# A change to a kernel

A Trainium2 kernel in raw Bass for eight cores. Each change is traced through the code before it is run; then its result is given, and at the end why.

## The inputs

From the reference program:

~~~python
kernel_name = 'mk_seq_preln_d1_jaxref_1024_330d30'
def setup_inputs(seed: int = 0):
    np.random.seed(seed)
    _w = jnp.asarray
    def _L0_attn_setup():
        import jax, jax.numpy as jnp
        import numpy as np
        KEY_DIM = 64
        key = jax.random.key(seed)
        ks = jax.random.split(key, 5)
        B, N, D, H, K, V = (2, 2048, 1024, 16, 64, 64)
        scale = 0.02
        return {'x': jax.random.normal(ks[0], (B, N, D), dtype=jnp.float32), 'query_proj': jax.random.normal(ks[1], (H, K, D), dtype=jnp.float32) * scale, 'key_proj': jax.random.normal(ks[2], (D, K), dtype=jnp.float32) * scale, 'value_proj': jax.random.normal(ks[3], (D, V), dtype=jnp.float32) * scale, 'output_proj': jax.random.normal(ks[4], (D, H, V), dtype=jnp.float32) * scale}
    _L0_attn_in = _L0_attn_setup()
    def _L0_ffn_setup():
        import jax, jax.numpy as jnp
        import numpy as np
        D_MODEL = 1024
        M = 64
        INNER = 16
        key = jax.random.key(seed)
        ks = jax.random.split(key, 9)
        def init(k, shape, fan_in):
            bound = 1.0 / np.sqrt(fan_in)
            return jax.random.uniform(k, shape, jnp.float32, -bound, bound)
        x = jax.random.normal(ks[0], (16, 4096, D_MODEL), dtype=jnp.float32)
        Win = init(ks[1], (D_MODEL, M), D_MODEL)
        bin_ = init(ks[2], (M,), D_MODEL)
        W1 = init(ks[3], (M, INNER), 1)
        b1 = init(ks[4], (M, INNER), 1)
        W2 = init(ks[5], (M, INNER), INNER)
        b2 = init(ks[6], (M,), INNER)
        Wout = init(ks[7], (M, D_MODEL), M)
        bout = init(ks[8], (D_MODEL,), M)
        return {'x': x, 'Win': Win, 'bin_': bin_, 'W1': W1, 'b1': b1, 'W2': W2, 'b2': b2, 'Wout': Wout, 'bout': bout}
    _L0_ffn_in = _L0_ffn_setup()
    _d = {
        "L0_attn_x": _L0_attn_in["x"],
        "L0_attn_query_proj": _L0_attn_in["query_proj"],
        "L0_attn_key_proj": _L0_attn_in["key_proj"],
        "L0_attn_value_proj": _L0_attn_in["value_proj"],
        "L0_attn_output_proj": _L0_attn_in["output_proj"],
        "L0_ffn_Win": _L0_ffn_in["Win"],
        "L0_ffn_bin_": _L0_ffn_in["bin_"],
        "L0_ffn_W1": _L0_ffn_in["W1"],
        "L0_ffn_b1": _L0_ffn_in["b1"],
        "L0_ffn_W2": _L0_ffn_in["W2"],
        "L0_ffn_b2": _L0_ffn_in["b2"],
        "L0_ffn_Wout": _L0_ffn_in["Wout"],
        "L0_ffn_bout": _L0_ffn_in["bout"],
    }
    _x0 = _d["L0_attn_x"]
    _d["L0_attn_x"] = jax.random.normal(jax.random.fold_in(jax.random.key(seed), 1), (4, 4096, 1024), dtype=_x0.dtype)
    del _x0
    return _d
~~~

## The kernel

This version passes the check below. Parts that the changes do not touch are left out, as marked.

~~~python
import contextlib
import numpy as np
import ml_dtypes
import concourse.bass as bass
import concourse.mybir as mybir
from concourse.bass_utils import run_bass_kernel_spmd
from concourse.alu_op_type import AluOpType as ALU
F32 = mybir.dt.float32
BF16 = mybir.dt.bfloat16
AF = mybir.ActivationFunctionType
D = 1024
DCH = 8
NOWN = 2048
NFULL = 4096
NHP = 8
NK = 4
NTW = 512
NTILES = 32
NSLAB = 8
# ... lines 20 to 27 stand in the diff
for _k, _hp, _a, _b in SEGS:
    SEG_AT.append(SEG_AT[-1] + _b - _a)
NG = SEG_AT[-1]
SEG_OF = [s for s in range(len(SEGS)) for _ in range(SEG_AT[s + 1] - SEG_AT[s])]
LAST = NK - 1
GROUPS = [[4 * b + t for t in range(4)] for b in range(LAST)] + [[12, 13], [14, 15]]
GROUP_OF = {t: gi for gi, ts in enumerate(GROUPS) for t in ts}
def last_part(s):
    return SEGS[s][3] == 32
def queries_of(s):
# ... lines 38 to 79 stand in the diff
USES = phase_a_order() + later_order()
# ... lines 81 to 86 stand in the diff
    then_inc = matmul = transpose = tensor_copy = tensor_scalar = tensor_tensor = wait_ge
    scalar_tensor_tensor = bn_stats = bn_aggr = wait_ge
SLOT = 92
SCORES = 22
# ... lines 91 to 103 stand in the diff
    head = {"pe": next(pe), "dve": next(dve)}
    counts = {w: {} for w in ("pe_s", "pe_v", "pe", "dve_s", "dve_v", "dve")}
    def run(which, gen, where):
        counts[where][now[0]] = counts[where].get(now[0], 0) + 1
# ... lines 108 to 119 stand in the diff
    for g in range(-2, NG + 1):
        now[0] = g
        forced = 0
        if g + 2 < NG:
            s = SEG_OF[g + 2]
# ... lines 125 to 135 stand in the diff
        s = SEG_OF[g]
        halves = pv_at(s, g - SEG_AT[s])
        forced += force([("sev", USE_NO["V", (SEGS[s][2] + h // 2) // 4, 0] + 1) for h in halves], "_v")
        pe_lag = min(pe_lag + PIECE * forced, PE_LAG)
# ... lines 140 to 147 stand in the diff
            t += switch + PIECE
            switch = 0
        pe_lag = max(0, pe_lag + t - SLOT)
        room = SLOT + (0 if g + 1 in SEG_AT else DVE_LAG)
        while head["dve"] is not None and ok(head["dve"][0], 1) and dve_lag + head["dve"][1] <= room:
            dve_lag += head["dve"][1]
            run("dve", dve, "dve")
        dve_lag = max(0, dve_lag - SLOT)
    return counts
def build_nc():
    nc = bass.Bass("TRN2", target_bir_lowering=False)
    x_own = nc.dram_tensor("x_own", [NOWN, D], F32, kind="ExternalInput").ap()
    x_oth = nc.dram_tensor("x_oth", [NOWN, D], F32, kind="ExternalInput").ap()
    wq_d = nc.dram_tensor("wq", [NHP, 128, DCH * 128], F32, kind="ExternalInput").ap()
    wk_d = nc.dram_tensor("wk", [128, DCH * 64], F32, kind="ExternalInput").ap()
    wv_d = nc.dram_tensor("wv", [128, DCH * 64], F32, kind="ExternalInput").ap()
    wp_d = nc.dram_tensor("wp", [128, DCH * D], F32, kind="ExternalInput").ap()
    win_d = nc.dram_tensor("win2", [128, DCH * 128], F32, kind="ExternalInput").ap()
    wout_d = nc.dram_tensor("wout2", [128, D], F32, kind="ExternalInput").ap()
    w1p_d = nc.dram_tensor("w1p", [128, 8], F32, kind="ExternalInput").ap()
# ... lines 168 to 171 left out
    bout_d = nc.dram_tensor("boutbc", [128, D], F32, kind="ExternalInput").ap()
    ident_d = nc.dram_tensor("ident", [128, 128], BF16, kind="ExternalInput").ap()
    out_d = nc.dram_tensor("out", [NOWN, D], F32, kind="ExternalOutput").ap()
    xo_r = x_own.rearrange("(t p) d -> t p d", p=128)
    xt_r = x_oth.rearrange("(t p) d -> t p d", p=128)
    out_r = out_d.rearrange("(t p) d -> t p d", p=128)
    def xtile(i):
        return xo_r[i] if i < OTILES else xt_r[i - OTILES]
    st = contextlib.ExitStack()
    with st:
        def sbuf(name, shape, dt):
            return st.enter_context(nc.sbuf_tensor(name, shape, dt))
        def psum(name, shape):
            return st.enter_context(nc.psum_tensor(name, shape, F32))
        def sem(name):
            return st.enter_context(nc.semaphore("sem_" + name))
        wqb = sbuf("wqb", [128, NHP, DCH, 128], BF16)
        xtra = sbuf("xtra", [128, 4, D], F32)
        wpb = xtra[:, :, :].rearrange("p t d -> p (t d)").bitcast(BF16).rearrange("p (c d) -> p c d", d=D)
        wkb = sbuf("wkb", [128, DCH, 128], BF16)
        wvb = sbuf("wvb", [128, DCH, 64], BF16)
        winb = sbuf("winb", [128, DCH, 128], BF16)
        woutb = sbuf("woutb", [128, D], BF16)
        identb = sbuf("identb", [128, 128], BF16)
        boutbc = sbuf("boutbc_s", [128, D], F32)
        ones1 = sbuf("ones1", [1, 128], F32)
        w1p = sbuf("w1p_s", [128, 8], F32)
        b1p = sbuf("b1p_s", [128, 8], F32)
        b1adj = sbuf("b1adj", [128, 8], F32)
        w2p = sbuf("w2p_s", [128, 8], F32)
        bin2 = sbuf("bin2_s", [128, 1], F32)
        b2h = sbuf("b2h_s", [128, 1], F32)
        mhalf = sbuf("mhalf", [128, 1], F32)
        lnst = sbuf("lnst", [128, 4, 12], F32)
        lnmv = sbuf("lnmv", [128, 4, 2], F32)
        lnve = sbuf("lnve", [128, 4, 1], F32)
        rstd = sbuf("rstd", [128, 4, 1], F32)
        k2t = sbuf("k2t", [128, NFULL], BF16)
        vab = sbuf("vab", [128, 32, 65], BF16)
        r1t = sbuf("r1t", [128, 5, DCH, NTW], BF16)
        qt = sbuf("qt", [128, 2, NHP, NTW], BF16)
# ... lines 213 to 219 stand in the diff
        g2b = sbuf("g2b", [128, NTW], BF16)
        s2sb = sbuf("s2sb", [128, NTW], F32)[:, :]
        hz = [sbuf(f"hz{q}", [128, NTW], F32)[:, :] for q in range(2)]
        hr = [sbuf(f"hr{q}", [128, NTW], F32)[:, :] for q in range(2)]
        gacc = [sbuf(f"gacc{q}", [128, NTW], F32)[:, :] for q in range(2)]
        zt = [hz[0][:, 0:256], hz[0][:, 256:512], hz[1][:, 0:256], hz[1][:, 256:512]]
        warm = sbuf("warm", [128, 1], F32)
        r2t = r1t[:, 4]
        sps = [psum("spa", [128, 1024]), psum("spb", [128, 1024])]
        obk = psum("ob", [128, 1024])
        side = [psum("sda", [128, NTW]), psum("sdb", [128, NTW])]
        osum = obk[:, :].rearrange("p (h x) -> p h x", h=2)[:, :, 0:260]
        idl = sem("ident_load")
        small = sem("small_loads")
        xl = [sem(f"xload{q}") for q in range(4)]
        xtl = [sem(f"xtra_load{q}") for q in range(4)]
        wkl, wvl, wpl, winl, woutl = (sem(n + "_load") for n in ("wk", "wv", "wp", "win", "wout"))
        wql = [sem(f"wq_load{c}") for c in range(NHP)]
        boutl = sem("bout_load")
        ost = [sem(f"ostore{q}") for q in range(4)]
        pset = sem("pool_set")
        wset = sem("warm_set")
        veps = sem("var_eps")
        rsd = sem("rstd_set")
        bad = sem("bout_added")
        b1s = sem("b1adj_set")
        bns = sem("bn_stats")
        agg = sem("ln_aggr")
        nrm = sem("normed")
        sev = sem("side_evac")
        oev = sem("o_evac")
        rcp = sem("z_recip")
        onr = sem("o_normed")
# ... lines 253 to 268 left out
        smm = sem("s_mm")
        smd = sem("side_mm")
        wkd = sem("wk_doubled")
        ptr = sem("first_transposed")
        pta = sem("first_transposes_moved_act")
        ptv = sem("first_transposes_moved_dve")
        kmm = sem("first_k_mm")
        kev = sem("first_k_evac")
# ... lines 277 to 282 stand in the diff
            else:
                e.wait_ge(xl[li % 4], 16 * (li // 4 + (li < 4)))
        def xt(li):
            return xtra[:, li - 4, :] if 4 <= li < 8 else xbuf[:, li % 4, :]
        def wait_ev(e, n):
            if n >= 0:
                e.wait_ge(sev, n + 1)
        kbank = [sps[1][:, 512:640], obk[:, 0:128]]
        qbank = [obk[:, 512 + 128 * i:640 + 128 * i] for i in range(3)] + [sps[1][:, 0:128]]
        def pe_side(te, note):
# ... lines 293 to 312 stand in the diff
                        r = te.matmul(bank[:], wkb[:, j, :], r1t[:, slab_buf(a), j, :],
                                      start=(j == 0), stop=(j == DCH - 1))
                elif kind == "V":
                    yield [free]
                    if a == 0:
                        te.wait_ge(wvl, 16)
                    wait_ev(te, n - 2)
                    for sl in range(4):
                        if sl:
                            yield []
                        for j in range(DCH):
                            r = te.matmul(bank[:, sl * 64:(sl + 1) * 64],
# ... lines 325 to 331 stand in the diff
                    for j in range(DCH):
                        if j:
                            yield []
                        r = te.matmul(bank[:], wqb[:, b, j, :], r1t[:, a, j, :],
                                      start=(j == 0), stop=(j == DCH - 1))
                elif kind == "ot":
                    yield [free, ("onr", 8 * a + b + 1)]
                    wait_ev(te, n - 2)
                    te.wait_ge(onr, 8 * a + b + 1)
                    view = bank[:, :].bitcast(BF16)
                    for c in range(4):
                        r = te.transpose(view[:, c * 128:(c + 1) * 128], on[:, b % 2, c, :], identb[:])
# ... lines 344 to 355 stand in the diff
                        r = te.matmul(bank[:], ot[:, blk % 2, c, t * 128:(t + 1) * 128],
# ... lines 357 to 366 stand in the diff
                        w = 128 * len(GROUPS[a])
                        r = te.matmul(bank[:, 0:w], winb[:, j, :], r2t[:, j, 0:w],
                                      start=(j == 0), stop=(j == DCH - 1))
                else:
                    gi, t = GROUP_OF[a], a % 4
                    yield [free, ("g2c", gi + 1)]
                    if a == 0 and b == 0:
                        te.wait_ge(woutl, 16)
                    wait_ev(te, n - 2)
                    te.wait_ge(g2c, gi + 1)
                    r = te.matmul(bank[:], g2b[:, t * 128:(t + 1) * 128],
                                  woutb[:, b * 512:(b + 1) * 512], start=True, stop=True)
                r.then_inc(smd, 1)
                note("smd", n + 1)
        def pv_half(te, s, h):
            k, hp, a, b = SEGS[s]
            n = SEG_AT[s + 1] - SEG_AT[s]
            i, hd = h // 2, h % 2
            g = SEG_AT[s] + i
# ... lines 386 to 392 left out
        def ln_stats_a(v, li):
            q = li % 4
            wait_x(v, li)
            v.bn_stats(lnst[:, q, 0:6], xt(li)[:, 0:512])
        def ln_stats_b(v, li):
            q = li % 4
            v.bn_stats(lnst[:, q, 6:12], xt(li)[:, 512:1024]).then_inc(bns, 1)
            v.wait_ge(bns, li + 1)
            v.bn_aggr(lnmv[:, q, :], lnst[:, q, :]).then_inc(agg, 1)
        def ln_stats(v, li):
            ln_stats_a(v, li)
            ln_stats_b(v, li)
# ... lines 405 to 442 stand in the diff
                                  bank[:, 0:256].rearrange("p (m d) -> p m d", d=64)).then_inc(sev, 1)
# ... lines 444 to 467 stand in the diff
                else:
                    t = a % 4
                    xh = xbuf[:, t, b * 512:(b + 1) * 512]
                    v.tensor_tensor(xh, xh, bank[:], op=ALU.add).then_inc(sev, 1)
                    note("sev", n + 1)
                    yield [], 70
                    v.wait_ge(sev, n + 1)
                    if a == 0 and b == 0:
# ... lines 476 to 486 stand in the diff
                    v.wait_ge(sev, n + 1)
                    ln_stats_a(v, li)
# ... lines 489 to 500 stand in the diff
                    for p in range(8):
                        yield [], 60
                        z, hh = hz[p % 2][:, 0:w], hr[p % 2][:, 0:w]
                        ga, gb = gacc[p % 2][:, 0:w], gacc[(p + 1) % 2][:, 0:w]
                        v.tensor_scalar(z, s2sb[:, 0:w], w1p[:, p:p + 1], b1adj[:, p:p + 1],
                                        op0=ALU.mult, op1=ALU.add).then_inc(ffn, 1)
                        yield [], 60
                        v.wait_ge(ffn, f + 2 * p + 1)
                        v.tensor_scalar(hh, z, 0.0, w2p[:, p:p + 1], op0=ALU.max,
                                        op1=ALU.mult).then_inc(ffn, 1)
                        if p:
                            yield [], 75
                            v.wait_ge(ffn, f + 2 * p + 2)
                        if p == 1:
                            v.scalar_tensor_tensor(ga, hr[0][:, 0:w], b2h[:], hh, op0=ALU.add,
                                                   op1=ALU.add).then_inc(gac, 1)
                        elif 1 < p < 7:
                            v.wait_ge(gac, 6 * a + p - 1)
                            v.tensor_tensor(ga, gb, hh, op=ALU.add).then_inc(gac, 1)
                        elif p == 7:
                            v.wait_ge(gac, 6 * a + 6)
                            v.tensor_tensor(g2b[:, 0:w], gb, hh, op=ALU.add).then_inc(g2c, 1)
                    note("g2c", a + 1)
        counts = pace(pe_side, dve_side)
        def run(gen, n):
            for _ in range(n):
                next(gen, None)
        block = st.enter_context(nc.Block())
        @block.tensor
        def _(te):
            gen = pe_side(te, lambda *a: None)
            next(gen)
            te.wait_ge(idl, 16)
            for step in range(5):
                if step < 4:
                    te.wait_ge(nrm, step + 1)
                    if step >= 2:
                        te.wait_ge(pta, step - 1)
# ... lines 539 to 545 stand in the diff
                    continue
                if i < 3:
                    te.wait_ge(pta, i + 1)
                else:
                    te.wait_ge(ptv, 1)
                if i == 0:
                    te.wait_ge(wql[0], 16)
                for j in range(DCH):
                    r = te.matmul(qbank[i], wqb[:, 0, j, :], r1t[:, 0, j, i * 128:(i + 1) * 128],
                                  start=(j == 0), stop=(j == DCH - 1))
                if i >= 2:
                    r.then_inc(qmm, 1)
                if i == 0:
                    te.wait_ge(wkd, 1)
                if i >= 2:
                    te.wait_ge(kev, i - 1)
                for j in range(DCH):
# ... lines 563 to 572 stand in the diff
                    r = g + 2 - SEG_AT[s]
                    if r == 0 and s > 0:
                        wait_ev(te, max(USE_NO.get(q, -1) for q in queries_of(s)))
                    if s == 0:
                        te.wait_ge(kev, min(r + 2, 4))
                    elif k == 0 and hp == 0 and (a + r) % 4 == 0:
                        wait_ev(te, USE_NO["K", (a + r) // 4, 0])
# ... lines 580 to 582 left out
                    for hh in range(2):
                        rows = slice(64 * hh, 64 * hh + 64)
                        if k < LAST:
                            q = qt[rows, k % 2, hp, :]
                        else:
                            i, q0 = hp % 4, 256 * (hp // 4)
                            q = qt[rows, k % 2, 2 * i:2 * i + 2, q0:q0 + 256]
                        mm = te.matmul(sps[g % 2][:, hh * 512:(hh + 1) * 512],
                                       k2t[rows, mc * 128:(mc + 1) * 128], q, start=True, stop=True)
                    mm.then_inc(smm, 1)
                else:
                    te.wait_ge(ex, g + 1)
                run(gen, counts["pe_v"].get(g, 0))
                if g >= 0:
                    s = SEG_OF[g]
                    k, hp, a, b = SEGS[s]
                    for h in pv_at(s, g - SEG_AT[s]):
                        if h == 0 and s > 0:
                            before = SEGS[s - 1]
                            if before[0] == 0:
                                te.wait_ge(oev, s)
                            else:
                                te.wait_ge(onr, 8 * before[0] + before[1] + 1)
                        if k == 0 and hp == 0 and h % 8 == 0:
                            wait_ev(te, USE_NO["V", (a + h // 2) // 4, 0])
                        pv_half(te, s, h)
                run(gen, counts["pe"].get(g, 0))
            run(gen, 1 << 20)
            wait_ev(te, USE_NO["ot", LAST, NHP - 1])
            for t in GROUPS[-1]:
                for h in range(2):
                    for c in (NHP - 2, NHP - 1):
                        r = te.matmul(sps[t % 2][:, h * 512:(h + 1) * 512],
                                      ot[:, LAST % 2, c, t % 4 * 128:(t % 4 + 1) * 128],
                                      wpb[:, c, h * 512:(h + 1) * 512], start=(c == NHP - 2),
                                      stop=(c == NHP - 1))
                r.then_inc(opt, 1)
            for n, t in enumerate(GROUPS[-1]):
                te.wait_ge(xad, n + 1)
                for h in range(2):
                    te.matmul(sps[t % 2][:, h * 512:(h + 1) * 512], ones1[:],
                              boutbc[0:1, h * 512:(h + 1) * 512], start=True, stop=False)
# ... lines 625 to 631 stand in the diff
            te.wait_ge(rtv, 1)
            for j in range(DCH):
                r = te.matmul(obk[:, 0:256], winb[:, j, :], r2t[:, j, 256:512],
                              start=(j == 0), stop=(j == DCH - 1))
            r.then_inc(s2t, 1)
            te.wait_ge(g2c, len(GROUPS))
            for t in GROUPS[-1]:
# ... lines 639 to 642 left out
        def o_out(v, s):
            k, hp, a, b = SEGS[s]
            v.wait_ge(pvd, s + 1)
            if k == 0:
                if a == 0:
                    v.tensor_copy(oacc[:, hp], osum).then_inc(oev, 1)
                else:
                    v.tensor_tensor(oacc[:, hp], oacc[:, hp], osum, op=ALU.add).then_inc(oev, 1)
            if last_part(s):
                n = 8 * k + hp
                src = oacc[:, hp] if k == 0 else osum
# ... lines 654 to 659 stand in the diff
                                    src[:, :, :, 0:64], zrec[:, n % 2].to_broadcast([128, 2, 4, 64]),
                                    op=ALU.mult)
                r.then_inc(onr, 1)
        @block.vector
        def _(v):
            ln_stats(v, 0)
            ln_stats(v, 1)
            ln_norm(v, 0)
            ln_norm(v, 1)
# ... lines 669 to 675 stand in the diff
                          side[1][:, :].bitcast(BF16).rearrange("p (j t) -> p j t", t=128)).then_inc(ptv, 1)
            v.wait_ge(qmm, 1)
            v.tensor_copy(qt[:, 0, 0, 0:384], obk[:, 512:896]).then_inc(qev, 1)
            v.wait_ge(qmm, 2)
            v.tensor_copy(qt[:, 0, 0, 384:512], qbank[3]).then_inc(qev, 1)
            gen = dve_side(v, lambda *a: None)
            next(gen)
            for g in range(-2, NG + 1):
                run(gen, counts["dve_s"].get(g, 0))
                if g > 0 and g in SEG_AT:
                    o_out(v, SEG_AT.index(g) - 1)
                if g == SEG_AT[32]:
                    v.wait_ge(small, 16 * 5)
                    v.scalar_tensor_tensor(b1adj[:], w1p[:], bin2[:], b1p[:], op0=ALU.mult, op1=ALU.add)
                run(gen, counts["dve_v"].get(g, 0))
                run(gen, counts["dve"].get(g, 0))
            run(gen, 1 << 20)
            for n, t in enumerate(GROUPS[-1]):
                li = NTILES + t
                v.wait_ge(opt, n + 1)
                v.tensor_tensor(xbuf[:, t % 4, :], xbuf[:, t % 4, :], sps[t % 2][:], op=ALU.add).then_inc(xad, 1)
                v.wait_ge(xad, n + 1)
                ln_stats(v, li)
                ln_norm(v, li)
            v.wait_ge(rtt, 2)
            v.tensor_copy(r2t[:, :, 384:512], side[1][:, :].bitcast(BF16).rearrange("p (j t) -> p j t", t=128)
                          ).then_inc(rtv, 1)
            for p in range(8):
                v.wait_ge(rel, p + 1)
                dst = g2b[:, 256:512] if p == 7 else gacc[p % 2][:, 0:256]
                if p == 0:
                    v.tensor_scalar(dst, zt[p % 4], w2p[:, p:p + 1], b2h[:], op0=ALU.mult,
                                    op1=ALU.add).then_inc(gtl, 1)
                else:
                    v.wait_ge(gtl, p)
                    v.scalar_tensor_tensor(dst, zt[p % 4], w2p[:, p:p + 1], gacc[(p + 1) % 2][:, 0:256],
                                           op0=ALU.mult, op1=ALU.add).then_inc(g2c if p == 7 else gtl, 1)
            for t in GROUPS[-1]:
                for h in range(2):
                    v.wait_ge(fot, 2 * (t - GROUPS[-1][0]) + h + 1)
                    xh = xbuf[:, t % 4, h * 512:(h + 1) * 512]
                    v.tensor_tensor(xh, xh, sps[t % 2][:, h * 512:(h + 1) * 512], op=ALU.add).then_inc(oad, 1)
        @block.scalar
        def _(sc):
# ... lines 720 to 723 left out
            for step in range(5):
                if step < 3:
                    sc.wait_ge(ptr, step + 1)
                    sc.activation(r1t[:, 0, :, step * 128:(step + 1) * 128],
                                  side[step % 2][:, :].bitcast(BF16).rearrange("p (j t) -> p j t", t=128),
                                  AF.Copy).then_inc(pta, 1)
                i = step - 1
# ... lines 731 to 737 left out
            sc.activation(r2t[:, :, 256:384], side[0][:, :].bitcast(BF16).rearrange("p (j t) -> p j t", t=128),
# ... lines 739 to 745 left out
            for n, t in enumerate(GROUPS[-1]):
                sc.wait_ge(oad, 2 * n + 2)
                sc.dma_start(out_r[t][:, 512:1024], xbuf[:, t % 4, 512:1024]).then_inc(osa, 16)
            sc.wait_ge(osa, 32)
        def rstd_of(e, li):
            q = li % 4
            e.wait_ge(agg, li + 1)
            e.tensor_scalar(lnve[:, q, :], lnmv[:, q, 1:2], EPS, None, op0=ALU.add).then_inc(veps, 1)
            e.wait_ge(veps, li + 1)
            e.tensor_tensor(rstd[:, q, :], lnve[:, q, :], mhalf[:], op=ALU.pow).then_inc(rsd, 1)
        @block.gpsimd
        def _(e):
            e.dma_start(wkb[:, :, 0:64], wk_d.rearrange("p (j m) -> p j m", m=64)).then_inc(wkl, 16)
            e.dma_start(wqb[:, 0], wq_d[0].rearrange("p (j m) -> p j m", m=128)).then_inc(wql[0], 16)
            e.memset(warm[:], 0.0).then_inc(wset, 1)
            e.memset(mhalf[:], -0.5)
            e.memset(ones1[:], 1.0)
            e.memset(vab[:, :, 64:65], 1.0).then_inc(pset, 1)
            e.wait_ge(pset, 1)
            for i in range(NTILES):
# ... lines 766 to 774 stand in the diff
                    e.wait_ge(nrm, 8)
                    e.dma_start(wpb, wp_d.rearrange("p (c d) -> p c d", d=D)).then_inc(wpl, 16)
            for ts in GROUPS[:-1]:
                for t in ts:
                    rstd_of(e, NTILES + t)
# ... lines 780 to 815 stand in the diff
            e.wait_ge(osp, 32)
    return nc
_NC_CACHE = {}
def _get_nc():
    if "nc" not in _NC_CACHE:
        _NC_CACHE["nc"] = build_nc()
    return _NC_CACHE["nc"]
def host_prep(inputs):
# ... lines 824 to 837 left out
    def chunks(w):
        return np.ascontiguousarray(w.reshape(DCH, 128, -1).transpose(1, 0, 2).reshape(128, -1))
    wq = Wq.transpose(2, 0, 1).reshape(DCH, 128, NHP, 128)
    common = {
        "wq": np.ascontiguousarray(wq.transpose(2, 1, 0, 3).reshape(NHP, 128, D)),
        "wk": chunks(Wk),
        "wv": chunks(Wv),
        "wp": chunks(Wp.transpose(1, 2, 0).reshape(D, D)),
# ... lines 846 to 852 left out
        "boutbc": np.ascontiguousarray(np.broadcast_to(bout, (128, D))),
# ... lines 854 to 856 left out
    for c in range(8):
# ... lines 858 to 861 left out
        in_maps.append(m)
    return in_maps
def kernel(**inputs):
    in_maps = host_prep(inputs)
    nc = _get_nc()
    res = run_bass_kernel_spmd(nc, in_maps, core_ids=list(range(8)))
# ... lines 868 to 872 left out
~~~

## The check

Each version is built for the chip and then run in the instruction-level simulator with its race detector on. The run must end, and the outputs must be finite and agree with the reference within bounds. A version can fail by a data race, a semaphore race, a deadlock, NaN or inf, wrong values, a read of memory that it has not written, or a refusal by the build. The simulator fills memory that was never written with NaN and refuses most reads of bytes that still belong to an earlier tile.

## Change 1, to the kernel above

~~~diff
--- before.py
+++ after.py
@@ -20,8 +20,8 @@
 OTILES = 16
 EPS = 1e-5
 NPT = 8
-SEGS = [(0, 0, 0, 4), (0, 1, 0, 4), (0, 0, 4, 8), (0, 1, 4, 8)]
-SEGS += [(0, hp, 0, 8) for hp in range(2, NHP)]
+SEGS = [(0, hp, 4 * sl, 4 * sl + 4) for sl in range(2) for hp in range(4)]
+SEGS += [(0, hp, 0, 8) for hp in range(4, NHP)]
 SEGS += [(0, hp, 4 * sl, 4 * sl + 4) for sl in range(2, NSLAB) for hp in range(NHP)]
 SEGS += [(k, hp, 0, 32) for k in range(1, NK) for hp in range(NHP)]
 SEG_AT = [0]
@@ -38,42 +38,37 @@
     k, i, a, b = SEGS[s]
     return [("Q", k, c) for c in ([i] if k < LAST else [2 * (i % 4), 2 * (i % 4) + 1])]
 def pv_at(s, r):
-    if SEGS[s][0] > 0 and r < 4:
-        return [[], [], [0, 1, 2, 3], [4, 5, 6, 7]][r]
-    return list(range(2 * r - 2, 2 * r + 2)) if r % 2 else []
+    d = 1 if SEGS[s][0] == 0 else 2
+    if r < d:
+        return []
+    if r < 3 * d:
+        return list(range(3 * (r - d), 3 * (r - d) + 3))
+    return [2 * r, 2 * r + 1]
 def phase_a_order():
-    def slab(s):
-        return [("tr", i, 0) for i in range(4 * s, 4 * s + 4)] + [("K", s, 0)]
     def q(k, *chunks):
         return [("Q", k, c) for c in chunks]
-    o = [("V", 0, 0)] + q(0, 1) + slab(1) + [("V", 1, 0)]
-    o += q(0, 2, 3, 4, 5, 6, 7)
+    o = [("V", 0, 0)] + q(0, 1, 2, 3) + [("K", 1, 0), ("V", 1, 0)] + q(0, 4, 5, 6, 7)
     for s in range(2, NSLAB):
-        o += slab(s) + [("V", s, 0)]
-    return o + q(1, 0) + [("ot", 0, hp) for hp in range(NHP - 1)]
+        o += [("K", s, 0), ("V", s, 0)]
+    return o + q(1, *range(NHP))
 def output_parts(b):
     op = [[("op", 4 * b + t, h) for h in range(2)] for t in range(4)]
-    rt = [("rt", 4 * b + t, 0) for t in range(4)]
     fo = [("fo", 4 * b + t, h) for t in range(4) for h in range(2)]
-    return [op[0], op[1], rt[0:1] + op[2], rt[1:2] + op[3], rt[2:4], [("s2", b, 0)], fo[0:4], fo[4:8]]
+    return op + [[], [("s2", b, 0)], fo[0:4], fo[4:8]]
 def later_order():
-    queries = [("Q", 1, c) for c in range(1, NHP)] + [("Q", k, c) for k in (2, 3) for c in range(NHP)]
     o = []
     for p in range(24):
         k, i = 1 + p // NHP, p % NHP
         if i == 0:
-            o += [("ot", k - 1, NHP - 1)]
             parts = output_parts(k - 1)
-        for _ in range(1 + p % 2):
-            o += [queries.pop(0)] if queries else []
-        o += [("ot", k, i - 1)] if i else []
+        o += [("Q", k + 1, i)] if k < LAST else []
         if k < LAST:
             o += parts[i]
         elif i < 4:
             o += parts[2 * i] + parts[2 * i + 1]
         else:
             o += [[("op", 12, 0), ("op", 12, 1), ("op", 13, 0), ("op", 13, 1)],
-                  [("rt", 12, 0), ("rt", 13, 0), ("s2", 3, 0)],
+                  [("s2", 3, 0)],
                   [("fo", t, h) for t in (12, 13) for h in range(2)],
                   [("oq", t, h) for t in (14, 15) for h in range(2)]][i - 4]
     return o + [("ot", LAST, NHP - 1)]
@@ -81,6 +76,20 @@
 USE_NO = {u: n for n, u in enumerate(USES)}
 def slab_buf(s):
     return s if s < 4 else 4 if s % 2 == 0 else 0
+def heads_moved(n):
+    k = 8 * LAST
+    return 16 * (n // 2 + 1) if n < k else 16 * (k // 2) + 32 * ((n - k) // 2 + 1)
+def transposes_after(p):
+    k, i = 1 + p // NHP, p % NHP
+    o = []
+    if k < LAST:
+        o += [("rt", 4 * (k - 1) + i - 1)] if 1 <= i <= 4 else []
+    else:
+        o += [("rt", 4 * (k - 1) + t) for t in {0: [0], 1: [1, 2], 2: [3]}.get(i, [])]
+        o += [("rt", t) for t in {4: [12], 5: [13]}.get(i, [])]
+    return o + ([("ot", k, i)] if p < 23 else [])
+AHEAD = [4, 4, 4, 3, 2, 0]
+AHEAD_1 = [4, 4, 2, 1, 0, 0]
 class Dry:
     def wait_ge(self, *a, **k):
         return self
@@ -91,13 +100,14 @@
 SWITCH = 20
 HALF = 12
 PIECE = 22
-PE_LAG = 45
+PE_LAG = 25
 DVE_LAG = 40
+TR_LAG = 6
 def pace(pe_side, dve_side):
     at = {}
     now = [-2]
-    def note(name, value):
-        at[name, value] = now[0]
+    def note(name, value, later=0):
+        at[name, value] = now[0] + later
     def ok(need, lag):
         return all(v <= 0 or at.get((name, v), 1 << 30) <= now[0] - lag for name, v in need)
     pe, dve = pe_side(Dry(), note), dve_side(Dry(), note)
@@ -108,12 +118,13 @@
         head[which] = next(gen, None)
     def force(want, where):
         n = 0
-        while not ok(want, 0):
-            if head["pe"] is not None and ok(head["pe"], 0):
+        while not ok(want, -TR_LAG):
+            mm = [("smd", v) for name, v in want if name == "sev"]
+            if not ok(mm, 0) and ok(head["pe"], -TR_LAG):
                 run("pe", pe, "pe" + where)
                 n += 1
             else:
-                assert head["dve"] is not None and ok(head["dve"][0], 0), (now, head)
+                assert head["dve"] is not None and ok(head["dve"][0], -TR_LAG), (now, head)
                 run("dve", dve, "dve" + where)
         return n
     pe_lag = dve_lag = 0
@@ -125,11 +136,14 @@
             mc = SEGS[s][2] + g + 2 - SEG_AT[s]
             want = [("sev", USE_NO.get(q, -1) + 1) for q in queries_of(s)]
             want.append(("sev", USE_NO.get(("K", mc // 4, 0), -1) + 1))
+            if g == -2:
+                want.append(("sev", USE_NO["V", 0, 0] + 1))
             forced += force(want, "_s")
         ends = [s for s in range(len(SEGS)) if g == SEG_AT[s + 1]]
         for s in ends:
             if last_part(s):
                 note("onr", 8 * SEGS[s][0] + SEGS[s][1] + 1)
+                note("otd", 8 * SEGS[s][0] + SEGS[s][1] + 1, TR_LAG)
             dve_lag += 110 if last_part(s) else 75
         if g < 0 or g >= NG:
             continue
@@ -140,8 +154,6 @@
         t = SCORES + HALF * len(halves) + (SWITCH if halves or forced else 0)
         switch = 0 if halves or forced else SWITCH
         while head["pe"] is not None and ok(head["pe"], 1):
-            if not halves and SEGS[s][0] > 0 and g - SEG_AT[s] > 1:
-                break
             if pe_lag + t + switch + PIECE - SLOT > PE_LAG:
                 break
             run("pe", pe, "pe")
@@ -213,7 +225,7 @@
         ot = sbuf("ot", [128, 2, NHP, NTW], BF16)
         ptu = sbuf("ptu", [128, NPT, 1024], BF16)
         xbuf = sbuf("xbuf", [128, 4, D], F32)
-        r1u = sbuf("r1u", [128, 2, D], BF16)
+        r1u = sbuf("r1u", [128, 4, D], BF16)
         oacc = sbuf("oacc", [128, NHP, 2, 260], F32)
         zrec = sbuf("zrec", [128, 2, 2, 4, 1], F32)
         on = sbuf("on", [128, 2, 4, 128], BF16)
@@ -277,6 +289,8 @@
         qmm = sem("first_q_mm")
         qev = sem("first_q_evac")
         pvd = sem("pv_mm")
+        trl = [sem(f"tile_transposed{q}") for q in range(4)]
+        otl = [sem(f"heads_transposed{q}") for q in range(2)]
         def wait_x(e, li):
             if 4 <= li < 8:
                 e.wait_ge(xtl[li - 4], 16)
@@ -293,20 +307,11 @@
             for n, (kind, a, b) in enumerate(USES):
                 bank = side[n % 2]
                 free = ("sev", n - 1)
-                if kind in ("tr", "rt"):
-                    li = a if kind == "tr" else NTILES + a
-                    yield [free, ("nrm", li + 1)]
+                if kind == "K":
+                    yield [free, ("trd", 4 * a + 4)]
                     wait_ev(te, n - 2)
-                    te.wait_ge(nrm, li + 1)
-                    view = bank[:, :].bitcast(BF16)
-                    for j in range(DCH):
-                        if j == 4:
-                            yield []
-                        r = te.transpose(view[:, j * 128:(j + 1) * 128],
-                                         r1u[:, li % 2, j * 128:(j + 1) * 128], identb[:])
-                elif kind == "K":
-                    yield [("sev", n)]
-                    wait_ev(te, n - 1)
+                    for q in range(4):
+                        te.wait_ge(trl[q], 16 * a)
                     for j in range(DCH):
                         if j:
                             yield []
@@ -325,7 +330,7 @@
                                           r1t[:, slab_buf(a), j, sl * 128:(sl + 1) * 128],
                                           wvb[:, j, :], start=(j == 0), stop=(j == DCH - 1))
                 elif kind == "Q":
-                    yield [free]
+                    yield [free, ("onr", 8 * (a - 2) + b + 1 if a >= 2 else 0)]
                     if a == 0:
                         te.wait_ge(wql[b], 16)
                     wait_ev(te, n - 2)
@@ -344,12 +349,13 @@
                 elif kind in ("op", "oq"):
                     blk, t = a // 4, a % 4
                     heads = NHP if kind == "op" else NHP - 2
-                    done = USE_NO["ot", blk, {0: NHP - 1, 12: 3, 14: 6}[a // 2 * 2 if blk == LAST else 0]]
-                    yield [free, ("sev", done + 1)]
+                    done = 8 * blk + ({12: 3, 14: 6}[a // 2 * 2] if blk == LAST else NHP - 1)
+                    yield [free, ("otd", done + 1)]
                     if a == 0 and b == 0:
                         te.wait_ge(wpl, 16)
                     wait_ev(te, n - 2)
-                    wait_ev(te, done)
+                    te.wait_ge(otl[done % 2], heads_moved(done))
+                    te.wait_ge(otl[1 - done % 2], heads_moved(done - 1))
                     for c in range(heads):
                         if c:
                             yield []
@@ -357,10 +363,13 @@
                                       wpb[:, c, b * 512:(b + 1) * 512],
                                       start=(c == 0), stop=(c == heads - 1))
                 elif kind == "s2":
-                    yield [("sev", n)]
+                    li = NTILES + GROUPS[a][-1]
+                    yield [free, ("trd", li + 1)]
                     if a == 0:
                         te.wait_ge(winl, 16)
-                    wait_ev(te, n - 1)
+                    wait_ev(te, n - 2)
+                    for t in GROUPS[a]:
+                        te.wait_ge(trl[t % 4], 16 * ((NTILES + t) // 4))
                     for j in range(DCH):
                         if j:
                             yield []
@@ -405,38 +414,35 @@
         def ln_norm(v, li):
             q = li % 4
             v.wait_ge(rsd, li + 1)
-            if 2 <= li < 6:
-                v.wait_ge(ptr, li - 1)
-            v.tensor_scalar(r1u[:, li % 2, :], xt(li), lnmv[:, q, 0:1], rstd[:, q, :],
+            if 4 <= li < 8:
+                v.wait_ge(ptr, li - 3)
+            elif li >= 8:
+                v.wait_ge(trl[q], 16 * (li // 4 - 1))
+            v.tensor_scalar(r1u[:, q, :], xt(li), lnmv[:, q, 0:1], rstd[:, q, :],
                             op0=ALU.subtract, op1=ALU.mult).then_inc(nrm, 1)
         def dve_side(v, note):
-            stats, norms = 5, 4
-            note("agg", stats)
+            stats = norms = 4
             late = []
             for n, (kind, a, b) in enumerate(USES):
-                if kind not in ("op", "rt", "s2", "fo"):
-                    ahead = [u[1] for u in USES[n:n + 4] if u[0] == "tr"]
-                    while ahead and stats <= ahead[-1]:
+                ahead = [4 * u[1] + (AHEAD[d] if u[1] > 1 else AHEAD_1[d])
+                         for d, u in enumerate(USES[n:n + 6]) if u[0] == "K"]
+                while ahead and norms < max(ahead):
+                    if stats <= min(norms + 1, NTILES - 1):
                         yield [], 70
                         ln_stats_a(v, stats)
                         yield [], 90
                         ln_stats_b(v, stats)
                         stats += 1
                         note("agg", stats)
-                    ahead = [u[1] for u in USES[n:n + 2] if u[0] == "tr"]
-                    while ahead and norms <= ahead[-1]:
+                    else:
                         yield [("agg", norms + 1)], 82
                         ln_norm(v, norms)
                         norms += 1
-                        note("nrm", norms)
+                        note("trd", norms, TR_LAG)
                 bank = side[n % 2]
                 yield [("smd", n + 1)], 42 if kind in ("V", "ot") else 70
                 v.wait_ge(smd, n + 1)
-                if kind == "tr":
-                    v.tensor_copy(r1t[:, slab_buf(a // 4), :, (a % 4) * 128:(a % 4 + 1) * 128],
-                                  bank[:, :].bitcast(BF16).rearrange("p (j t) -> p j t", t=128)
-                                  ).then_inc(sev, 1)
-                elif kind == "K":
+                if kind == "K":
                     v.tensor_copy(k2t[:, a * 512:(a + 1) * 512], bank[:]).then_inc(sev, 1)
                 elif kind == "V":
                     v.tensor_copy(vab[:, 4 * a:4 * a + 4, 0:64],
@@ -444,24 +450,16 @@
                 elif kind == "Q":
                     v.tensor_copy(qt[:, a % 2, b, :], bank[:]).then_inc(sev, 1)
                 elif kind == "ot":
-                    src = bank[:, :].bitcast(BF16)[:, 0:512]
-                    if a < LAST:
-                        v.tensor_copy(ot[:, a % 2, b, :], src).then_inc(sev, 1)
-                    else:
-                        i, q0 = b % 4, 256 * (b // 4)
-                        v.tensor_copy(ot[:, a % 2, 2 * i:2 * i + 2, q0:q0 + 256],
-                                      src.rearrange("p (c t) -> p c t", c=2)).then_inc(sev, 1)
+                    i, q0 = b % 4, 256 * (b // 4)
+                    v.tensor_copy(ot[:, a % 2, 2 * i:2 * i + 2, q0:q0 + 256],
+                                  bank[:, :].bitcast(BF16)[:, 0:512].rearrange("p (c t) -> p c t", c=2)
+                                  ).then_inc(sev, 1)
                 elif kind in ("op", "oq"):
                     t = a % 4
                     if b == 0:
                         wait_x(v, NTILES + a)
                     xh = xbuf[:, t, b * 512:(b + 1) * 512]
                     v.tensor_tensor(xh, xh, bank[:], op=ALU.add).then_inc(sev, 1)
-                elif kind == "rt":
-                    t = a % 4
-                    v.tensor_copy(r2t[:, :, t * 128:(t + 1) * 128],
-                                  bank[:, :].bitcast(BF16).rearrange("p (j t) -> p j t", t=128)
-                                  ).then_inc(sev, 1)
                 elif kind == "s2":
                     w = 128 * len(GROUPS[a])
                     v.tensor_copy(s2sb[:, 0:w], bank[:, 0:w]).then_inc(sev, 1)
@@ -476,11 +474,11 @@
                         v.wait_ge(boutl, 16)
                     v.tensor_tensor(xh, xh, boutbc[:, b * 512:(b + 1) * 512], op=ALU.add).then_inc(bad, 1)
                 note("sev", n + 1)
-                if late and kind != "rt":
+                if late:
                     li = late.pop()
                     yield [("agg", li + 1)], 82
                     ln_norm(v, li)
-                    note("nrm", li + 1)
+                    note("trd", li + 1, TR_LAG)
                 if kind == "op" and b == 1:
                     li = NTILES + a
                     yield [], 70
@@ -489,12 +487,12 @@
                     yield [], 90
                     ln_stats_b(v, li)
                     note("agg", li + 1)
-                    late.append(li)
-                if kind == "rt" and late:
-                    li = late.pop()
-                    yield [("agg", li + 1)], 82
-                    ln_norm(v, li)
-                    note("nrm", li + 1)
+                    if n + 1 < len(USES) and USES[n + 1][0] == "op":
+                        late.append(li)
+                    else:
+                        yield [("agg", li + 1)], 82
+                        ln_norm(v, li)
+                        note("trd", li + 1, TR_LAG)
                 if kind == "s2":
                     f = 16 * a
                     v.wait_ge(sev, n + 1)
@@ -539,7 +537,7 @@
                     view = side[step % 2][:, :].bitcast(BF16)
                     for j in range(DCH):
                         r = te.transpose(view[:, j * 128:(j + 1) * 128],
-                                         r1u[:, step % 2, j * 128:(j + 1) * 128], identb[:])
+                                         r1u[:, step, j * 128:(j + 1) * 128], identb[:])
                     r.then_inc(ptr, 1)
                 i = step - 1
                 if i < 0:
@@ -563,10 +561,11 @@
                     r = te.matmul(kbank[i % 2], wkb[:, j, :], r1t[:, 0, j, i * 128:(i + 1) * 128],
                                   start=(j == 0), stop=(j == DCH - 1))
                 r.then_inc(kmm, 1)
-            te.wait_ge(pset, 1)
-            te.wait_ge(qev, 2)
             for g in range(-2, NG):
                 run(gen, counts["pe_s"].get(g, 0))
+                if g == -2:
+                    te.wait_ge(pset, 1)
+                    te.wait_ge(qev, 2)
                 if g + 2 < NG:
                     s = SEG_OF[g + 2]
                     k, hp, a, b = SEGS[s]
@@ -625,7 +624,7 @@
                 te.wait_ge(nrm, NTILES + t + 1)
                 view = side[n][:, :].bitcast(BF16)
                 for j in range(DCH):
-                    r = te.transpose(view[:, j * 128:(j + 1) * 128], r1u[:, t % 2, j * 128:(j + 1) * 128],
+                    r = te.transpose(view[:, j * 128:(j + 1) * 128], r1u[:, t % 4, j * 128:(j + 1) * 128],
                                      identb[:])
                 r.then_inc(rtt, 1)
             te.wait_ge(rta, 1)
@@ -654,6 +653,8 @@
                 src = src.rearrange("p h (c e) -> p h c e", e=65)
                 if k == 0:
                     v.wait_ge(oev, s + 1)
+                if n >= 2:
+                    v.wait_ge(otl[n % 2], heads_moved(n - 2))
                 v.reciprocal(zrec[:, n % 2], src[:, :, :, 64:65]).then_inc(rcp, 1)
                 v.wait_ge(rcp, n + 1)
                 r = v.tensor_tensor(on[:, n % 2].rearrange("p c (h e) -> p h c e", h=2),
@@ -669,7 +670,6 @@
             ln_stats(v, 2)
             ln_norm(v, 2)
             ln_stats(v, 3)
-            ln_stats(v, 4)
             ln_norm(v, 3)
             v.wait_ge(ptr, 4)
             v.tensor_copy(r1t[:, 0, :, 384:512],
@@ -766,9 +766,8 @@
                 rstd_of(e, i)
                 if i == 2:
                     e.dma_start(wvb[:], wv_d.rearrange("p (j m) -> p j m", m=64)).then_inc(wvl, 16)
-                if 2 <= i <= NHP:
-                    e.dma_start(wqb[:, i - 1], wq_d[i - 1].rearrange("p (j m) -> p j m", m=128)
-                                ).then_inc(wql[i - 1], 16)
+                for c in {2: [1], 3: [2, 3], 5: [4], 6: [5], 7: [6], 8: [7]}.get(i, []):
+                    e.dma_start(wqb[:, c], wq_d[c].rearrange("p (j m) -> p j m", m=128)).then_inc(wql[c], 16)
                 if i == 20:
                     e.dma_start(winb[:], win_d.rearrange("p (j m) -> p j m", m=128)).then_inc(winl, 16)
                     e.dma_start(woutb[:], wout_d).then_inc(woutl, 16)
@@ -780,36 +779,71 @@
                 for t in ts:
                     e.wait_ge(bad, 2 * t + 2)
                     e.dma_start(out_r[t], xbuf[:, t % 4, :]).then_inc(ost[t % 4], 16)
+                for t in ts:
+                    if t + 4 < OTILES:
+                        e.wait_ge(ost[t % 4], 16 * (t // 4 + 1))
+                        e.dma_start(xbuf[:, t % 4, :], xo_r[t + 4]).then_inc(xl[t % 4], 16)
             for t in GROUPS[-1]:
                 rstd_of(e, NTILES + t)
             for q in range(4):
                 e.wait_ge(ost[q], 16 * (NK if q < 2 else NK - 1))
+        def tile_transpose(e, li, dst):
+            e.wait_ge(nrm, li + 1)
+            e.dma_start_transpose(dst, r1u[:, li % 4, :]).then_inc(trl[li % 4], 16)
+        def head_transpose(e, k, i):
+            n = 8 * k + i
+            if i == 0 and k >= 2:
+                wait_ev(e, USE_NO["op", 4 * (k - 2) + 3, 1])
+            e.wait_ge(onr, n + 1)
+            if k < LAST:
+                e.dma_start_transpose(ot[:, k % 2, i, :].rearrange("p (c t) -> p c t", c=4),
+                                      on[:, n % 2].rearrange("p c t -> p (c t)")).then_inc(otl[n % 2], 16)
+            else:
+                q0 = 256 * (i // 4)
+                for c in range(2):
+                    e.dma_start_transpose(
+                        ot[:, k % 2, 2 * (i % 4) + c, q0:q0 + 256].rearrange("p (c t) -> p c t", c=2),
+                        on[:, n % 2, 2 * c:2 * c + 2].rearrange("p c t -> p (c t)")).then_inc(otl[n % 2], 16)
         @block.sync
         def _(e):
             e.dma_start(identb[:], ident_d).then_inc(idl, 16)
             for i in range(4):
                 e.dma_start(xbuf[:, i, :], xtile(i)).then_inc(xl[i], 16)
             for i in range(4, 8):
-                wait_x(e, i - 3)
+                wait_x(e, i - 2)
                 e.dma_start(xt(i), xtile(i)).then_inc(xtl[i - 4], 16)
-            for i in range(8, NTILES):
-                e.wait_ge(nrm, i - 7 if i < 12 else i - 3)
+            for i in range(8, 12):
+                e.wait_ge(nrm, i - 7)
                 e.dma_start(xt(i), xtile(i)).then_inc(xl[i % 4], 16)
-                if i == 12:
+            for i in range(4, NTILES):
+                sl = i // 4
+                if i >= 8:
+                    e.wait_ge(nrm, i + 1)
+                    src = xtile(i + 4) if i < NTILES - 4 else xo_r[i % 4]
+                    e.dma_start(xbuf[:, i % 4, :], src).then_inc(xl[i % 4], 16)
+                if sl in (5, 6, 7) and i % 4 == 0:
+                    wait_ev(e, max(n for n, u in enumerate(USES) if u[0] in "KVQ" and u[1] == (0 if u[0] == "Q" else sl - 2)
+                                   and (u[0] != "Q" or sl == 5)))
+                tile_transpose(e, i, r1t[:, slab_buf(sl), :, i % 4 * 128:i % 4 * 128 + 128])
+                if i == 10:
                     e.dma_start(w1p[:], w1p_d).then_inc(small, 16)
                     e.dma_start(b1p[:], b1p_d).then_inc(small, 16)
                     e.dma_start(w2p[:], w2p_d).then_inc(small, 16)
                     e.dma_start(bin2[:], bin2_d).then_inc(small, 16)
                     e.dma_start(b2h[:], b2h_d).then_inc(small, 16)
-                if i == 24:
+                if i == 20:
                     e.dma_start(boutbc[:], bout_d).then_inc(boutl, 16)
-            for t in range(4):
-                e.wait_ge(nrm, NTILES - 3 + t)
-                e.dma_start(xbuf[:, t, :], xo_r[t]).then_inc(xl[t], 16)
-            for k in range(1, NK):
-                for t in range(4):
-                    e.wait_ge(ost[t], 16 * k)
-                    e.dma_start(xbuf[:, t, :], xo_r[4 * k + t]).then_inc(xl[t], 16)
+            for hp in range(NHP):
+                head_transpose(e, 0, hp)
+            for p in range(24):
+                for u in transposes_after(p):
+                    if u[0] == "ot":
+                        head_transpose(e, u[1], u[2])
+                    else:
+                        t = u[1]
+                        if t == GROUPS[GROUP_OF[t]][0]:
+                            wait_ev(e, USE_NO["s2", GROUP_OF[t] - 1, 0] if t else USE_NO["V", 6, 0])
+                        tile_transpose(e, NTILES + t, r2t[:, :, t % 4 * 128:t % 4 * 128 + 128])
             for n, t in enumerate(GROUPS[-1]):
                 e.wait_ge(oad, 2 * n + 1)
                 e.dma_start(out_r[t][:, 0:512], xbuf[:, t % 4, 0:512]).then_inc(osp, 16)
~~~

### Trace

1. The diff in order.
   - `SEGS`: 8 short segments for hp 0..3, then hp 4..7 whole, then slabs 2..7.
   - `pv_at`: three halves per step.
   - `phase_a_order`, `output_parts`, `later_order`: "tr" and "rt" uses go, and "ot" stays only for the last head.
   - `heads_moved`, `transposes_after`, `AHEAD`: new.
   - `pace`: lags and notes `trd`, `otd`.
   - `r1u`: 2 to 4 slots. Semaphores `trl[4]`, `otl[2]` are new.
   - `pe_side`: K, s2 and op wait on DMA transposes.
   - `ln_norm`, `dve_side`: slot waits and lookahead.
   - PE prologue: `pset`/`qev` waits move behind the first V.
   - `o_out`: waits `otl`.
   - Pool: `wqb` schedule and reloads of `xbuf`.
   - SP: tile and head transposes.

2. `pv_at`. For k=0 with 4 chunks, r=1 gives 0,1,2, r=2 gives 3,4,5, r=3 gives 6,7: eight halves once each, none above chunk r. For 8 chunks r=3..7 continues 6..15. For k>0, r=2..5 gives 0..11, r=6 gives 12,13, r=31 gives 62,63. Chunk 0 is consumed by r=3 at the latest, well inside the 8 slots of `ptu`.

3. Segment dependencies. Does a score of slab 1 precede its keys? The first slab 1 segment is (0,0,4,8), and `k == 0 and hp == 0 and (a + r) % 4 == 0` waits K(1). The `a == 0` segments still write `oacc[:, hp]` before any add. hp 4..7 use a=0. `oev` increments once per k=0 segment, so `te.wait_ge(oev, s)` stays exact.

4. Prologue move. V(0) uses `side[0]`, last emptied under `pta` 3, which PE awaited at i=2. Its matmuls read `r1t` columns 384:512 after `ptv` 1. Scores and PV still follow `qev` 2 and `pset`. DVE's write of `vab` columns 0:64 no longer follows PE's `pset` wait, but its bytes are disjoint from Pool's memset of column 64. PV reads both after both waits.

5. Tile transposes and `trl`. Tiles 4..31 give `trl[q]` = 16·(li//4): tile 4 gives 16, tile 31 gives 112, tile 32 gives 128, tile 45 gives 176. K(1) waits 16 on four semaphores and K(7) waits 112. s2(3) waits 16·(44//4)=176 on slots 0 and 1. Can two DMAs on one semaphore mix? `ln_norm` of li waits `16 * (li // 4 - 1)` before `nrm`, and SP issues li only after `nrm`, so li-4 has landed. Tiles 4..7 overwrite slots that PE transposed under `ptr` 1..4. Tiles 46 and 47 wait 160, tiles 42 and 43. One transposing stream exists, SP, which satisfies the serialization that the Trainium skill's DMA page demands between streams.

6. Overwriting `r1t`. Slab 5 lands in buffer 0. The comprehension takes the last of Q(0,*), K(3), V(3), and all readers of slab 0 precede those on PE. Slab 6 waits V(4) for buffer 4, and slab 7 waits V(5) for buffer 0. Tile 32 into `r2t` waits V(6). Groups 1, 2, 3 wait s2(0), s2(1), s2(2). All readers close.

7. Could DVE wait on a transpose that waits on a later DVE evacuation? At V(s), d=5 names K(s+3) with AHEAD 0, so norms reach tile 4s+11. It needs tile 4s+7 moved, in slab s+1, which waits V(s-1), done. At K(s), d=4 reaches tile 4s+9, needing tile 4s+5 and again V(s-1). Stats of tile 25 need its load at i=21, behind V(3), done before K(4). No cycle.

8. x loads. SP loads 8..11 after `nrm` 1..4, then tile i+4 after `nrm` i+1, and at i=28..31 `xo_r[0..3]`. `xl[0]` counts tile 0, six tiles 8..28, then tile 32: 8 loads, matching 16·8. Pool reloads t+4 after `ost[t % 4]` reaches 16·(t//4+1), giving 16·9 for li=36. The store is complete, so the xbuf overwrite is ordered.

9. Weights. wq chunks 1..7 all appear. Chunk 7 follows `rstd_of(8)`, needing `agg` 9. DVE computes those stats before evacuating Q(0,4), since K(2) stands at d=4, so Q(0,7) is not starved.

10. Head transposes. `otl[n % 2]`: n=0 gives 16, n=22 gives 192, n=24 gives 224, n=30 gives 320. For k=3 two DMAs make 32. DVE waits `heads_moved(n - 2)` before rewriting `on[:, n % 2]`, so n and n-2 never overlap on one semaphore. op(12) waits `otl[1]` 256 and `otl[0]` 256, heads 27 and 26. oq waits 320 and 288. The last head, 31, is moved by PE and needs no `otl`.

11. Layout. Source `on` is [128, 4·128], and the destination row i is viewed (c t), each 128-block transposed in its place, as the old PE code did. For k=3, `2 * (i % 4) + c` with columns q0:q0+256 equals the former rearranged copy. bf16, destination SBUF, 128 partitions: these satisfy the skill's DMA transpose constraints, and SP is an HWDGE issuer. `ot[k % 2]` reuse waits op(3,1) for k=2 and op(7,1) for k=3.

12. Does SP's order block `o_out`? Head 9 follows tile 32, which needs op(0,1), the second use after Q(2,0). `o_out` of head 11, two segments later, waits head 9. A segment has 32 steps with 24 PE pieces, about one piece per step, so op(0) is done well before. At k=3, head 25 follows tiles 41 and 42. op 10 begins after 32 pieces, and head 27's `o_out` comes at the end of the fourth segment. Head 24 follows tile 40, needed by head 26. The margin is two segments. The exact `counts` cannot be formed by hand, so this keeps some doubt.

13. Normalisation order. Consecutive op uses defer the norm through `late`. op(8) is normalised after op(9,0) evacuates, and op(11,1) precedes s2, so it is immediate. `nrm` therefore rises in tile order, and s2(2) finds its four tiles.

14. Q reuse. Q(2,b) overwrites `qt[0,b]` after `onr` b+1 in the pacing, so the readers on PE come earlier and `smd` orders DVE behind them.

15. Space. The printed tensors sum to 206352 bytes with r1u at 8192, against about 208 KiB usable by the skill's SBUF page: about 6,400 bytes remain.

16. Weighing. No fault was followed to a failure. The riskiest new access is DVE's rewrite of `on[:, n % 2]` against a DMA still reading it, closed by `v.wait_ge(otl[n % 2], heads_moved(n - 2))`. The residual risks are a stall through SP's fixed order and the builder's treatment of the three-dimensional transpose destination. The forecast is a pass.

Verdict before the run: it passes the check (chance of passing: 77 in 100).

### Result

The version deadlocked.

~~~text
DeadlockException: Deadlock detected!
simulate(): machine quiescent with 5 timeline(s) still parked — deadlock:
  Core 0: DVE waits for PE, PE waits for SP, SP waits for DVE.
  Core 0: DVE is stuck at I-13334 (EventSemaphore, just before kernel.py:658): sem_pv_mm (Sem167) is 62 and must be >= 63. PE I-4817 (Matmult, kernel.py:396) would add 1, but comes 13 instructions after I-4804, where PE is stuck; 21 more instructions would add to it.
  Core 0: PE is stuck at I-4804 (EventSemaphore, just before kernel.py:377): sem_tile_transposed2 (Sem170) is 112 and must be >= 128. SP I-16493 (DmaTransposeAnt, kernel.py:792) would add 16, but comes 3 instructions after I-16490, where SP is stuck; 2 more instructions would add to it.
  Core 0: SP is stuck at I-16490 (EventSemaphore, just before kernel.py:799): sem_o_normed (Sem140) is 10 and must be >= 11. DVE I-13338 (TensorTensor, kernel.py:660) would add 1, but comes 4 instructions after I-13334, where DVE is stuck; 21 more instructions would add to it.
  Core 0: PL is stuck at I-16225 (EventSemaphore, just before kernel.py:781): sem_bout_added (Sem132) is 0 and must be >= 2. DVE I-13392 (TensorTensor, kernel.py:475) would add 1, but comes 58 instructions after I-13334, where DVE is stuck; 27 more instructions would add to it.
  Core 0: ACT is stuck at I-14698 (EventSemaphore, just before kernel.py:736): sem_s_mm (Sem157) is 353 and must be >= 354. PE I-4809 (Matmult, kernel.py:589) would add 1, but comes 5 instructions after I-4804, where PE is stuck; 670 more instructions would add to it.
~~~

## Trying a fix

DVE's `o_out` for segment 62 (k=1, hp 2, head 10) wants `pvd` 63. PE, which owes those PV matmuls, is held in front of them in `s2` of group 0, at `trl[2]` 128: tile 34. SP issues that tile only after head 10, whose `onr` 11 is DVE's own stalled work. `transposes_after` puts tile 34 behind head 10 and tile 35 behind head 11, yet `note("trd", ..., TR_LAG)` counts a tile as moved six steps after its norm. At above one piece per step, the 112 pieces before `s2` end inside segment 62, so the new need `("trd", li + 1)` lets it in too early. The pacing must also require the heads that SP sends before the group's last tile. Groups 2 and 3 have the same gap; one derived need covers all and keeps SP's order.

~~~diff
--- before.py
+++ after.py
@@ -89,4 +89,7 @@
         o += [("rt", t) for t in {4: [12], 5: [13]}.get(i, [])]
     return o + ([("ot", k, i)] if p < 23 else [])
+def heads_before(t):
+    order = [u for p in range(24) for u in transposes_after(p)]
+    return 8 + sum(u[0] == "ot" for u in order[:order.index(("rt", t))])
 AHEAD = [4, 4, 4, 3, 2, 0]
 AHEAD_1 = [4, 4, 2, 1, 0, 0]
@@ -365,5 +368,5 @@
                 elif kind == "s2":
                     li = NTILES + GROUPS[a][-1]
-                    yield [free, ("trd", li + 1)]
+                    yield [free, ("trd", li + 1), ("otd", heads_before(GROUPS[a][-1]))]
                     if a == 0:
                         te.wait_ge(winl, 16)
~~~

The helper yields head counts 12, 20, 26 and 29 for the four groups, so `s2` enters PE's order only after the `o_out` calls that release its tiles. Group 0 moves to the fifth segment of its block, leaving about 120 steps for `s2`, the remaining queries and the `fo` uses. No semaphore count or allocation changes. The remaining risk is what the deadlock hid: wrong values from the transpose layout, or a later race in blocks 2 and 3. Chance of passing: 74 in 100.

The patched version stopped with an error in the simulator.

~~~text
RuntimeError: Attempt to update semaphore #102 sem_xload0 in software dma but it must start at 0 and instead its value is 128
~~~

### A second try, on top of the first

The first fault is gone: the run passes `s2` of group 0, and another fault that it hid shows. `sem_xload0` is `xl[0]`. SP adds to it for tile 0, for the six tiles 8 to 28 and for tile 32: eight loads, 128. The change then lets Pool issue `e.dma_start(xbuf[:, t % 4, :], xo_r[t + 4])` on the same `xl[t % 4]`. A DMA from Pool is a software one, and the message requires its semaphore to be 0 at its first use; the Trainium skill's DMA page says the same. All four slots of `xl` share the slip, and `xtl` would not do, since SP raised it too. The Pool reloads of tiles 36 to 47 need four semaphores of their own, and `wait_x` must count on those, as `ost` already does for Pool's stores.

~~~diff
--- before.py
+++ after.py
@@ -295,7 +295,10 @@
         trl = [sem(f"tile_transposed{q}") for q in range(4)]
         otl = [sem(f"heads_transposed{q}") for q in range(2)]
+        xrl = [sem(f"x_reload{q}") for q in range(4)]
         def wait_x(e, li):
             if 4 <= li < 8:
                 e.wait_ge(xtl[li - 4], 16)
+            elif li >= NTILES + 4:
+                e.wait_ge(xrl[li % 4], 16 * (li // 4 - NTILES // 4))
             else:
                 e.wait_ge(xl[li % 4], 16 * (li // 4 + (li < 4)))
@@ -786,5 +789,5 @@
                     if t + 4 < OTILES:
                         e.wait_ge(ost[t % 4], 16 * (t // 4 + 1))
-                        e.dma_start(xbuf[:, t % 4, :], xo_r[t + 4]).then_inc(xl[t % 4], 16)
+                        e.dma_start(xbuf[:, t % 4, :], xo_r[t + 4]).then_inc(xrl[t % 4], 16)
             for t in GROUPS[-1]:
                 rstd_of(e, NTILES + t)
~~~

Each `xrl` starts at 0 and gets three loads: 16 for tiles 36 to 39, 32 for 40 to 43, 48 for 44 to 47, which is what `wait_x` now awaits; tiles 32 to 35 still count 128 on `xl`. Each later increment follows `bad`, hence DVE's earlier wait. Four more semaphores, near number 180, stay under 256. What remains is a fault in blocks 2 and 3 or in the transposed values, not yet reached by a run. Chance of passing: 78 in 100.

The patched version passed the check.

The pass confirms both patches together: no deadlock, no refusal of a Pool load, outputs within bounds; the patched version was not run on a chip. They cure both faults. The first gives up an earlier `s2` in the paced order, the second spends four semaphores. The order in `transposes_after` is another place to mend the first, not tried here. "Groups 2 and 3 have the same gap" omits group 1, whose tile 39 stands behind head 19.

## Why change 1 failed

Each engine's stream and SP's DMA list are fixed program orders, so a wait in one is satisfiable only if nothing ahead of its producer depends on what the wait blocks. Before the change, PE transposed tiles and heads itself in the one paced order that also holds `s2`, each `ot` use with its need on `onr`, so the pacing counted every head that stood ahead of `s2`. A chip would hang too: the waits are unsatisfiable in program order, which the Trainium skill's page on debugging hangs lists as a cause.

The second rule, from the simulator's refusal, is that a software DMA's semaphore must be 0 at its first use. Before the change the printed loads on `xl` all came from SP, the reloads behind `ost` among them.

The trace in hindsight. Step 12 went wrong in its conclusion, "The margin is two segments." Its premise, "A segment has 32 steps with 24 PE pieces, about one piece per step, so op(0) is done well before", holds for op(0), but it tested only whether PE might be late for SP. The reverse question, whether PE could need a tile queued behind a head not yet finished, was not asked.

The printed constants answer it roughly, if the uses of `phase_a_order` are done by g = 256. A steady step costs 22 + 2·12 + 20 = 66 of `SLOT` 92, leaving 26 for pieces of 22, about 1.18 per step. The 112 pieces before `s2` block 0 then take about 95 steps after g = 256, which ends near 351, just short of the end of segment 62.

Step 7's "No cycle" covered only DVE and the slabs of `r1t`. Step 16 listed "a stall through SP's fixed order" as residual, yet step 12 had followed it in one direction only.

Step 8 missed the second fault. Its counts, 16·8 and then 16·9, recount correctly, and it names SP and Pool as the issuers, but it did not ask what value `xl` holds at Pool's first load, and so it passed over the move of the reloads to Pool on a semaphore already raised. The `heads_moved` values in step 10 hold.

To carry over. When transposes move from the consuming engine's own stream to another queue with a hand-written order, compare that order with the paced position of every consumer, in both directions: for each queued item, ask whether anything ahead of it waits on work that its consumer still blocks. When a DMA moves to Pool, and so becomes a software one, check that its semaphore is 0 at its first use there, as well as its totals.
